# A change to a kernel

A Trainium2 kernel in raw Bass. Each change is traced through the code before it is run; then its result is given, and at the end why.

## The inputs

The reference program's inputs, by name, type and shape:

~~~text
x: float32 [32, 128, 256]
ctx_1024: float32 [32, 128, 256]
L0_xattn_Wq: float32 [256, 256]
L0_xattn_Wk: float32 [256, 256]
L0_xattn_Wv: float32 [256, 256]
L0_ffn_gamma: float32 [256]
L0_ffn_beta: float32 [256]
L0_ffn_Wr: float32 [256, 8]
L0_ffn_br: float32 [8]
L0_ffn_W1: float32 [8, 256, 1024]
L0_ffn_b1: float32 [8, 1024]
L0_ffn_W2: float32 [8, 1024, 256]
L0_ffn_b2: float32 [8, 256]
L1_xattn_Wq: float32 [256, 256]
L1_xattn_Wk: float32 [256, 256]
L1_xattn_Wv: float32 [256, 256]
L1_xattn_Wo: float32 [256, 256]
L1_xattn_pre_g: float32 [256]
L1_xattn_pre_b: float32 [256]
L1_xattn_ln_g: float32 [256]
L1_xattn_ln_b: float32 [256]
L1_ffn_gate_w: float32 [256, 8]
L1_ffn_gate_b: float32 [8]
L1_ffn_expert_w: float32 [8, 256, 256]
L1_ffn_expert_b: float32 [8, 256]
L2_ffn_Wr: float32 [256, 8]
L2_ffn_W1: float32 [8, 256, 1024]
L2_ffn_W2: float32 [8, 1024, 256]
L3_xattn_Wq: float32 [256, 256]
L3_xattn_Wkv: float32 [256, 512]
L3_xattn_Wo: float32 [256, 256]
L3_xattn_rel_bias: float32 [32, 16]
L3_ffn_gate: float32 [256, 8]
L3_ffn_W1: float32 [8, 256, 512]
L3_ffn_b1: float32 [8, 512]
L3_ffn_W2: float32 [8, 512, 256]
L3_ffn_b2: float32 [8, 256]
~~~

## The kernel

This version passes the check below. Parts that the changes do not touch are left out, as marked.

~~~python
from contextlib import ExitStack, contextmanager
import concourse.bass as bass
from concourse import mybir
F32 = mybir.dt.float32
F32R = mybir.dt.float32r
I32 = mybir.dt.int32
U32 = mybir.dt.uint32
ALU = mybir.AluOpType
ACT = mybir.ActivationFunctionType
AX = mybir.AxisListType
P = 128
D = 256
DC = D // P
S = 32
E = 8
BANK = 512
EPS = 1e-5
LAYERS = 4
BLK = 512
BT = BLK // P
SLOTS_TOP2 = 2 * S * P + E * BLK
CAP = S * P // E
FAR = 1 << 20
RING = 4
class Signal:
    def __init__(self, sem):
        self.sem = sem
        self.base = 0
    def at(self, n):
        return self.base + n
    def advance(self, n):
        self.base += n
class Signals:
# ... lines 34 to 39 stand in the diff
        self.cn_ready = Signal(sem("cn_ready"))
        self.st_ready = Signal(sem("st_ready"))
        self.xs_ready = Signal(sem("xs_ready"))
        self.rs_ready = Signal(sem("rs_ready"))
        self.filled = Signal(sem("filled"))
# ... lines 45 to 52 left out
        self.q_ready = Signal(sem("q_ready"))
        self.av_done = Signal(sem("av_done"))
        self.o_read = Signal(sem("o_read"))
# ... lines 56 to 59 left out
        self.s_done = Signal(sem("s_done"))
        self.nm_ready = Signal(sem("nm_ready"))
        self.ac_ready = Signal(sem("ac_ready"))
# ... lines 63 to 79 left out
        self.pool_chain = Signal(sem("pool_chain"))
        self.dve_chain = Signal(sem("dve_chain"))
        self.passed = Signal(sem("passed"))
        self.rows = [Signal(sem(f"rows{j}")) for j in range(RING)]
        self.ring = [Signal(sem(f"ring{j}")) for j in range(RING)]
class Mem:
    pass
class Chain:
    def __init__(self, eng, steps):
        self.eng, self.sem, self.count = eng, steps.sem, steps.base
        self.steps, self.i, self.per = steps, None, 0
    def link(self, ins, apart=None):
        self.count += 1
        ins.then_inc(self.sem, 1)
        self.eng.wait_ge(self.sem, self.count if self.i is None else self.i * self.per + self.count)
        if apart:
            self.eng.sem_inc(apart.sem, 1)
# ... lines 97 to 105 left out
    def close(self):
        self.steps.base = self.count
def past(n):
    return isinstance(n, int) and n <= 0
def tile(buf, i):
    return buf[:, bass.ds(i, 1), :].rearrange("p a d -> p (a d)")
def cols(buf, i):
    return buf[:, bass.ds(i, 1)]
# ... lines 114 to 116 left out
def rounds(eng, lo, hi, step):
    with eng.Fori(lo // step, (hi - lo + step - 1) // step + lo // step) as r:
        yield r * step + lo % step
# ... lines 120 to 126 left out
def attention(nc, m, l):
# ... lines 128 to 134 left out
    ctx = ExitStack()
    with ctx:
        def sb(name, shape, dt=F32):
            return ctx.enter_context(nc.sbuf_tensor(f"{name}_{l}", shape, dt))
# ... lines 139 to 159 left out
        on = sb("on", [P, D])
# ... lines 161 to 168 left out
        def run(eng, body, chain=None, per=0):
# ... lines 170 to 188 left out
        def chunks(bank):
            return bank[:, :].rearrange("p (j c) -> p j c", c=P)
        block = ctx.enter_context(nc.Block())
        @block.sync
        def _(sp):
            sp.dma_start(wq[:, :, :], m.d["wq"][l]).then_inc(g.w_in.sem, 16)
# ... lines 195 to 212 stand in the diff
            tt = nc.gpsimd.tensor_tensor
            def body(n, u):
                pool.wait_ge(g.st_ready.sem, g.st_ready.at(n + 1))
                c.link(tt(rs[u][:, 4:5], mv[u][:, 1:2], m.eps[:, 0:1], ALU.add))
                if l != 1:
                    tt(rs[u][:, 0:1], rs[u][:, 4:5], m.half[:, 0:1], ALU.pow).then_inc(g.rs_ready.sem, 1)
                    return
                c.link(tt(rs[u][:, 0:1], rs[u][:, 4:5], m.half[:, 0:1], ALU.pow))
                c.link(tt(rs[u][:, 1:2], rs[u][:, 0:1], rs[u][:, 0:1], ALU.mult))
                c.link(tt(rs[u][:, 1:2], rs[u][:, 1:2], mv[u][:, 1:2], ALU.mult))
                c.link(tt(rs[u][:, 1:2], rs[u][:, 1:2], m.eps[:, 0:1], ALU.add))
                c.link(tt(rs[u][:, 2:3], rs[u][:, 1:2], m.half[:, 0:1], ALU.pow))
                c.link(tt(rs[u][:, 0:1], rs[u][:, 0:1], rs[u][:, 2:3], ALU.mult))
                c.link(tt(rs[u][:, 4:5], mv[u][:, 3:4], m.eps[:, 0:1], ALU.add))
                tt(rs[u][:, 3:4], rs[u][:, 4:5], m.half[:, 0:1], ALU.pow).then_inc(g.rs_ready.sem, 1)
            with rounds(pool, 0, S, 2) as n:
# ... lines 229 to 232 left out
            c.close()
        @block.vector
        def _(dve):
            c = Chain(dve, g.dve_chain)
# ... lines 237 to 240 left out
            def spread(k):
                src = bankA[:, k * P:(k + 1) * P].unsqueeze(1).broadcast_to([P, HP, P])
                if l == 0:
                    return v.scalar_tensor_tensor(kT[:, k, :, :], src, 0.0, bc(mask, P), ALU.max, ALU.mult)
                return v.tensor_tensor(kT[:, k, :, :], src, bc(mask, P), ALU.mult)
            def copy(dst, src):
                if l == 0:
# ... lines 248 to 253 stand in the diff
                c.link(v.bn_stats(st[u][:, 0:6], tile(m.x, n)), apart=g.passed)
# ... lines 255 to 260 stand in the diff
                if ahead == 2:
                    stats(n + 1, 1 - u)
                if front:
                    if l == 2:
                        dve.wait_ge(g.ctx_in[1 - u].sem, context(f, 1 - u))
# ... lines 266 to 278 left out
                if ahead:
# ... lines 280 to 286 left out
                    v.tensor_scalar(xs[:, :], tile(m.x, n), mv[u][:, 0:1], rs[u][:, 0:1], ALU.subtract, ALU.mult
                                    ).then_inc(g.xs_ready.sem, 1)
                if back:
# ... lines 290 to 299 left out
                    if l == 1:
                        v.tensor_tensor(tile(m.xn, b).rearrange("p (h d) -> p h d", h=H), heads[:, :, 0:DH],
                                        bc(rd[:, :], DH), ALU.mult).then_inc(g.o_read.sem, 1)
                    elif l == 3:
                        v.tensor_tensor(on[:, :].rearrange("p (h d) -> p h d", h=H), heads[:, :, 0:DH],
                                        bc(rd[:, :], DH), ALU.mult).then_inc(g.o_read.sem, 1)
                    else:
                        c.link(v.tensor_tensor(on[:, :].rearrange("p (h d) -> p h d", h=H), heads[:, :, 0:DH],
                                               bc(rd[:, :], DH), ALU.mult))
                        v.tensor_tensor(tile(m.x, b), tile(m.x, b), on[:, :], ALU.add).then_inc(g.o_read.sem, 1)
                if ahead and l == 0:
                    dve.wait_ge(g.tr_done.sem, g.tr_done.at(n + 1))
                    v.tensor_copy(acT[:, :, :], chunks(bankA)).then_inc(g.ac_ready.sem, 1)
                if front:
                    for i in range(G):
                        dve.wait_ge(g.s_done.sem, g.s_done.at(G * f + i + 1))
# ... lines 316 to 326 left out
                        ins.then_inc(g.nm_ready.sem, 1)
# ... lines 328 to 330 left out
        def _(act):
            nc.scalar.preload_act_table(ACT.Exp)
            def body(t, u, back, front, ahead, out):
                b, f, n = t, t + 1, t + 2
                def outputs():
                    act.wait_ge(g.ot_tr.sem, g.ot_tr.at(b + 1))
                    nc.scalar.activation(oT[:, :, :], bankT[:, 0:D].rearrange("p (k c) -> p k c", k=2),
                                         ACT.Copy).then_inc(g.ot_ready.sem, 1)
                if back:
# ... lines 340 to 347 left out
                    nc.scalar.activation(oF[:, :, :], chunks(bankO)[:, 0:G, :], ACT.Copy).then_inc(g.of_ready.sem, 1)
                if ahead and l in (1, 3):
# ... lines 350 to 358 left out
                    ins.then_inc(g.ac_ready.sem, 1)
                if front:
                    for i in range(G):
                        act.wait_ge(g.nm_ready.sem, g.nm_ready.at(G * f + i + 1))
# ... lines 363 to 375 left out
        def _(pe):
# ... lines 377 to 389 left out
            def body(t, u, back, front, ahead, out):
                o, b, f, n = t - 1, t, t + 1, t + 2
                if front:
                    if l == 2:
                        pe.wait_ge(g.xs_ready.sem, g.xs_ready.at(f + 1))
# ... lines 395 to 397 left out
                    else:
                        pe.wait_ge(g.ac_ready.sem, g.ac_ready.at(f + 1))
# ... lines 400 to 416 left out
                if back:
                    for i in range(G):
                        q = G * b + i
                        pe.wait_ge(g.ex_ready.sem, g.ex_ready.at(q + 1))
                        if i == 0 and not past(b) and not (l == 3 and out):
                            pe.wait_ge(g.o_read.sem, g.o_read.at(b))
# ... lines 423 to 435 left out
                if ahead and l != 2:
                    pe.wait_ge(g.xs_ready.sem, g.xs_ready.at(n + 1))
# ... lines 438 to 453 left out
                if front:
                    if l == 2 or not ahead:
                        pe.wait_ge(g.k_ready.sem, g.k_ready.at(f + 1))
                    for i in range(G):
                        k, r = divmod(4 * i, HP)
                        mm(bankR[i][:, :], qT[:, k, :], kT[:, k, r:r + 4, :].rearrange("p j c -> p (j c)"),
                           start=True, stop=True).then_inc(g.s_done.sem, 1)
                if back and l == 3:
                    pe.wait_ge(g.o_read.sem, g.o_read.at(b + 1))
                    flip(bankT, on, DC).then_inc(g.ot_tr.sem, 1)
            run(pe, body)
    for signal, n in ((g.w_in, 16 * NW), (g.ctx_in[0], 8 * S), (g.ctx_in[1], 8 * S), (g.tr_done, S * (l != 2)), (g.cn_ready, S * (l == 1)),
                      (g.st_ready, S), (g.rs_ready, S), (g.xs_ready, S), (g.t_done, G * S), (g.ex_ready, G * S),
                      (g.pt_ready, G * S), (g.q_done, S), (g.av_done, G * S), (g.o_read, S), (g.of_ready, S), (g.bt_done, S),
                      (g.ot_tr, S * (l == 3)), (g.ot_ready, S * (l == 3)), (g.y_done, S * (l == 3)),
                      (g.y_read, S * (l == 3)), (g.s_done, G * S), (g.nm_ready, G * S), (g.ac_ready, S * (l != 2)),
                      (g.k_done, S), (g.k_ready, S), (g.v_ready, S)):
        signal.advance(n)
def gates(nc, m, l):
    g = m.sig
    ctx = ExitStack()
    with ctx:
        def sb(name, shape, dt=F32):
            return ctx.enter_context(nc.sbuf_tensor(f"{name}_g{l}", shape, dt))
# ... lines 478 to 486 left out
        block = ctx.enter_context(nc.Block())
# ... lines 488 to 494 left out
        def _(sp):
            sp.dma_start(wr[:, :, :], m.d["wr"][l]).then_inc(g.w_in.sem, 16)
        @block.gpsimd
        def _(pool):
# ... lines 499 to 502 left out
            pool.wait_ge(g.st_ready.sem, g.st_ready.at(1))
# ... lines 504 to 514 left out
        def _(dve):
# ... lines 516 to 524 left out
            dve.sem_inc(g.st_ready.sem, 1)
            dve.wait_ge(g.rs_ready.sem, g.rs_ready.at(1))
            def logits(n, i):
                dve.wait_ge(g.s_done.sem, g.s_done.at(n + 1))
                v.tensor_copy(tile(m.lg, n), lg[i][:, 0:E]).then_inc(g.q_ready.sem, 1)
            def body(n, i):
# ... lines 531 to 536 left out
                if l == 0:
                    c.link(v.tensor_scalar(xr[i][:, :], tile(m.x, n), mean, rstd, ALU.subtract, ALU.mult))
                    v.tensor_scalar(xs[i][:, :], xr[i][:, :], rs[:, 1, bass.ds(n, 1)], None, ALU.mult
                                    ).then_inc(g.xs_ready.sem, 1)
                    v.tensor_tensor(tile(m.x, n), tile(m.x, n), xr[i][:, :], ALU.add)
                else:
                    v.tensor_scalar(xs[i][:, :], tile(m.x, n), mean, rstd, ALU.subtract, ALU.mult
                                    ).then_inc(g.xs_ready.sem, 1)
                if not past(n - 1):
# ... lines 546 to 549 left out
            with rounds(dve, 2, S, 2) as n:
                c.enter(n, 2, PER)
                for i in range(2):
                    body(n + i, i)
            c.leave(S, 2)
            for i in range(2):
                logits(S - 2 + i, i)
# ... lines 557 to 562 stand in the diff
                    nc.scalar.activation(tile(m.xn, n), xs[i][:, :], ACT.Copy).then_inc(g.v_ready.sem, 1)
                act.wait_ge(g.tr_done.sem, g.tr_done.at(n + 1))
                if not past(n - 1):
                    act.wait_ge(g.s_done.sem, g.s_done.at(n - 1))
                src = tr[i][:, 0:D].rearrange("p (k c) -> p k c", k=DC)
# ... lines 568 to 571 left out
                else:
                    if l == 1:
                        nc.scalar.activation(tile(m.xn, n), tr[i][:, 0:D], ACT.Copy)
                    ins = nc.scalar.activation(xT[i][:, :, :], src, ACT.Copy)
                ins.then_inc(g.ac_ready.sem, 1)
            pairs(act, body)
        @block.tensor
        def _(pe):
            pe.wait_ge(g.w_in.sem, g.w_in.at(16))
            def transposes(n, i):
                pe.wait_ge(g.xs_ready.sem, g.xs_ready.at(n + 1))
                if not past(n - 1):
                    pe.wait_ge(g.ac_ready.sem, g.ac_ready.at(n - 1))
# ... lines 585 to 587 left out
            def logits(n, i):
                pe.wait_ge(g.ac_ready.sem, g.ac_ready.at(n + 1))
                if not past(n - 1):
                    pe.wait_ge(g.q_ready.sem, g.q_ready.at(n - 1))
# ... lines 592 to 594 left out
                ins.then_inc(g.s_done.sem, 1)
# ... lines 596 to 604 left out
    for signal, n in ((g.w_in, 16), (g.st_ready, 1), (g.rs_ready, 1), (g.s_done, S), (g.q_ready, S),
                      (g.xs_ready, S), (g.tr_done, S), (g.v_ready, S * (l != 1)), (g.ac_ready, S)):
        signal.advance(n)
def route(nc, m, l):
    g = m.sig
    TOP = 1 if l == 2 else 2
    ctx = ExitStack()
    with ctx:
        def sb(name, shape, dt=F32):
            return ctx.enter_context(nc.sbuf_tensor(f"{name}_r{l}", shape, dt))
        br = sb("br", [P, E])
        pr = sb("pr", [P, S, E])
        left = sb("left", [P, S, E])
# ... lines 618 to 632 left out
        block = ctx.enter_context(nc.Block())
        @block.sync
        def _(sp):
            sp.dma_start(br[:, :], m.d["rbias"][l]).then_inc(g.w_in.sem, 16)
        @block.scalar
        def _(act):
            act.wait_ge(g.xs_ready.sem, g.xs_ready.at(1))
            nc.scalar.activation(pr[:, :, :], a[:, :, :], ACT.Exp).then_inc(g.pt_ready.sem, 1)
        @block.tensor
        def _(pe):
            pe.wait_ge(g.nm_ready.sem, g.nm_ready.at(1))
            flat = ohs[:, :, :].rearrange("p s e -> p (s e)")
            nc.tensor.matmul(bankA[:, 0:S * E], m.before[:, :], flat, start=True, stop=True)
            nc.tensor.matmul(bankB[:, 0:S * E], m.ones[:, :], flat, start=True, stop=True).then_inc(g.s_done.sem, 1)
        @block.vector
        def _(dve):
# ... lines 649 to 655 left out
            v.tensor_tensor(a[:, :, :], a[:, :, :], bc(red[:, :], E), ALU.subtract).then_inc(g.xs_ready.sem, 1)
# ... lines 657 to 676 left out
            ins.then_inc(g.nm_ready.sem, 1)
# ... lines 678 to 683 left out
            dve.wait_ge(g.s_done.sem, g.s_done.at(1))
# ... lines 685 to 718 left out
            for i in range(TOP):
                c.link(v.tensor_tensor(dst[:, :, :], oh[i][:, :, :], pos[:, :, :], ALU.mult))
                c.link(v.tensor_reduce(red[:, :], dst[:, :, :], op=ALU.add, axis=AX.X))
                if l == 2:
# ... lines 723 to 727 left out
                    c.link(v.tensor_copy(m.slot[0][:, :], red[:, :]))
                else:
                    c.link(v.tensor_copy(m.take[i][:, :], red[:, :]))
                    c.link(v.tensor_copy(m.slot[i][:, :], red[:, :]))
            c.close()
    for signal, n in ((g.w_in, 16), (g.xs_ready, 1), (g.pt_ready, 1), (g.nm_ready, 1), (g.s_done, 1)):
        signal.advance(n)
def scatter(nc, m, l):
    g = m.sig
    TOP = 1 if l == 2 else 2
    NS = E * CAP if l == 2 else SLOTS_TOP2
    ctx = ExitStack()
    with ctx:
        row = [ctx.enter_context(nc.sbuf_tensor(f"row{j}_s{l}", [P, D], F32)) for j in range(RING)]
        idx = [ctx.enter_context(nc.sbuf_tensor(f"idx{j}_s{l}", [P, 2], I32)) for j in range(RING)]
        block = ctx.enter_context(nc.Block())
        def lap(eng, body):
            for j in range(RING):
                body(j, j)
# ... lines 747 to 773 stand in the diff
                        m.d["slots"][0:NS, :], bass.IndirectOffsetOnAxis(ap=idx[j][:, i:i + 1].bitcast(U32), axis=0),
                        row[j][:, :], None, bounds_check=NS - 1, oob_is_err=False).then_inc(g.rows[j].sem, 16)
# ... lines 776 to 783 stand in the diff
    g = m.sig
    F = {0: 1024, 2: 1024, 3: 512}[l]
    FC = F // P
    NB = E if l == 2 else 24
    WIDTH = DC * F + FC + FC * D
    ctx = ExitStack()
    with ctx:
        def sb(name, shape, dt=F32):
            return ctx.enter_context(nc.sbuf_tensor(f"{name}_e{l}", shape, dt))
        w = [sb(f"w{i}", [P, WIDTH]) for i in range(2)]
        b2 = [sb(f"b2{i}", [P, D]) for i in range(2)]
        w1h, w1l = sb("w1h", [P, DC, F], F32R), sb("w1l", [P, DC, F], F32R)
        w2h, w2l = sb("w2h", [P, FC, D], F32R), sb("w2l", [P, FC, D], F32R)
        xh, xl = sb("xh", [P, DC, BLK], F32R), sb("xl", [P, DC, BLK], F32R)
        hh, hl = sb("hh", [P, FC, BLK], F32R), sb("hl", [P, FC, BLK], F32R)
        free = m.xn[:, :, :].rearrange("p s d -> p (s d)")
        xb = [free[:, i * BT * D:(i + 1) * BT * D].rearrange("p (t d) -> p t d", t=BT) for i in range(2)]
        yb = [free[:, (2 + i) * BT * D:(3 + i) * BT * D].rearrange("p (t d) -> p t d", t=BT) for i in range(2)]
        xT = free[:, 4 * BT * D:4 * BT * D + DC * BLK].rearrange("p (k c) -> p k c", k=DC)
# ... lines 803 to 809 left out
        block = ctx.enter_context(nc.Block())
        def pairs(eng, body, lo=0):
# ... lines 812 to 819 left out
        def _(sp):
            def wait(signal, n):
                sp.wait_ge(signal.sem, signal.at(n))
# ... lines 823 to 828 left out
            def weights_in(n, i):
                if not past(n - 1):
                    wait(g.h_low, (n - 1) * FC)
# ... lines 832 to 834 left out
            def rows_out(n, i):
                wait(g.q_ready, 2 * (n + 1))
# ... lines 837 to 866 left out
        def _(pe):
            mm = nc.tensor.matmul
            def transposes(n, i):
                pe.wait_ge(g.rows_in[i].sem, there(g.rows_in, n, i))
                if not past(n):
                    pe.wait_ge(g.ac_ready.sem, g.ac_ready.at(2 * n))
# ... lines 873 to 883 left out
            def products(n, i, ahead):
                pe.wait_ge(g.w1_low.sem, g.w1_low.at(DC * (n + 1)))
                pe.wait_ge(g.x_low.sem, g.x_low.at(DC * (n + 1)))
                for f in range(FC):
# ... lines 888 to 891 left out
                    three(up[f % 4][:, :], [(w1h[:, k, c], w1l[:, k, c], xh[:, k, :], xl[:, k, :])
                                            for k in range(DC)]).then_inc(g.s_done.sem, 1)
                if ahead:
                    transposes(n + 1, 1 - i)
                pe.wait_ge(g.h_low.sem, g.h_low.at((n + 1) * FC))
                for h in range(2):
                    if not past(n):
                        pe.wait_ge(g.q_ready.sem, g.q_ready.at(n * 2 - 1 + h))
# ... lines 900 to 911 left out
        def _(act):
            def body(n, i):
                w1, b1, w2 = view(i)
                act.wait_ge(g.weights_in[i].sem, there(g.weights_in, n, i))
                if not past(n):
                    act.wait_ge(g.s_done.sem, g.s_done.at(n * FC))
                for k in range(DC):
                    nc.scalar.activation(w1h[:, k, :], w1[:, k, :], ACT.Copy).then_inc(g.w1_high.sem, 1)
                for k in range(DC):
# ... lines 921 to 928 left out
                    ins.then_inc(g.ac_ready.sem, 1)
                if not past(n):
                    act.wait_ge(g.v_done.sem, g.v_done.at(2 * n))
                for f in range(FC):
                    q = n * FC + f
                    nc.scalar.activation(w2h[:, f, :], w2[:, f, :], ACT.Copy).then_inc(g.w2_high.sem, 1)
                    act.wait_ge(g.s_done.sem, g.s_done.at(q + 1))
# ... lines 936 to 941 left out
        def _(dve):
# ... lines 943 to 945 left out
            def body(n, i):
# ... lines 947 to 949 left out
                for k in range(DC):
                    dve.wait_ge(g.ac_ready.sem, g.ac_ready.at(2 * n + k + 1))
                    if not past(n):
                        dve.wait_ge(g.s_done.sem, g.s_done.at(n * FC))
# ... lines 954 to 968 left out
            def add(n, i, h):
# ... lines 970 to 976 left out
                if l == 2:
                    v.tensor_copy(out, src).then_inc(g.q_ready.sem, 1)
                else:
                    v.tensor_tensor(out, src, b2[i][:, :].unsqueeze(1).broadcast_to([P, 2, D]),
                                    ALU.add).then_inc(g.q_ready.sem, 1)
# ... lines 982 to 984 left out
    for signal, n in ((g.tr_done, 2 * NB), (g.ac_ready, 2 * NB), (g.s_done, NB * FC), (g.pt_ready, NB * FC),
                      (g.v_done, 2 * NB), (g.q_ready, 2 * NB), (g.w1_high, DC * NB), (g.w1_low, DC * NB),
                      (g.x_high, DC * NB), (g.x_low, DC * NB), (g.w2_high, FC * NB), (g.h_high, FC * NB),
                      (g.h_low, FC * NB)):
        signal.advance(n)
    for i in range(2):
        for signal in (g.rows_in[i], g.weights_in[i], g.rows_out[i]):
# ... lines 992 to 994 left out
def combine(nc, m, l):
    g = m.sig
    TOP = 1 if l == 2 else 2
    NS = E * CAP if l == 2 else SLOTS_TOP2
    ctx = ExitStack()
    with ctx:
        row = [ctx.enter_context(nc.sbuf_tensor(f"row{j}_c{l}", [P, TOP, D], F32)) for j in range(RING)]
        idx = [ctx.enter_context(nc.sbuf_tensor(f"idx{j}_c{l}", [P, 2], I32)) for j in range(RING)]
        block = ctx.enter_context(nc.Block())
        def lap(eng, body):
            for j in range(RING):
                body(j, j)
            with rounds(eng, RING, S, RING) as t:
                for j in range(RING):
                    body(t + j, j)
# ... lines 1010 to 1012 left out
        def _(act):
            def body(t, j):
                if not past(t - RING + 1):
                    act.wait_ge(g.rows[j].sem, gathered(t - RING, j))
                for i in range(TOP):
                    ins = nc.scalar.activation(idx[j][:, i:i + 1], cols(m.take[i], t), ACT.Copy)
                ins.then_inc(g.xs_ready.sem, 1)
            lap(act, body)
        @block.gpsimd
        def _(pool):
            def body(t, j):
                pool.wait_ge(g.xs_ready.sem, g.xs_ready.at(t + 1))
                if not past(t - RING + 1):
                    pool.wait_ge(g.o_read.sem, g.o_read.at(t - RING + 1))
                pool.sem_inc(g.passed.sem, 1)
                for i in range(TOP):
                    nc.gpsimd.indirect_dma_start(
                        row[j][:, i, :], None, m.d["ys"][0:NS, :],
                        bass.IndirectOffsetOnAxis(ap=idx[j][:, i:i + 1].bitcast(U32), axis=0),
                        bounds_check=NS - 1, oob_is_err=False).then_inc(g.rows[j].sem, 16)
            lap(pool, body)
        @block.vector
        def _(dve):
            c = Chain(dve, g.dve_chain)
            def body(t, j):
                dve.wait_ge(g.rows[j].sem, gathered(t, j))
                for i in range(TOP):
                    ins = nc.vector.scalar_tensor_tensor(tile(m.x, t), row[j][:, i, :], cols(m.wt[i], t),
                                                         tile(m.x, t), ALU.mult, ALU.add)
                    if i + 1 < TOP:
                        c.link(ins)
                ins.then_inc(g.o_read.sem, 1)
            for j in range(RING):
                body(j, j)
            with rounds(dve, RING, S, RING) as t:
                c.enter(t, RING, TOP - 1)
                for j in range(RING):
# ... lines 1050 to 1117 stand in the diff
        g.ring[i].advance(16 * E // 2)
def mixture(nc, m):
    g = m.sig
    SE = P // E
    ctx = ExitStack()
    with ctx:
        def sb(name, shape, dt=F32):
            return ctx.enter_context(nc.sbuf_tensor(f"{name}_m", shape, dt))
# ... lines 1126 to 1128 left out
        be = sb("be", [P, SE, D])
# ... lines 1130 to 1137 left out
        tr, ys, add = m.bank[0], m.bank[2:6], m.bank[6]
        block = ctx.enter_context(nc.Block())
        @block.sync
        def _(sp):
            sp.dma_start(br[:, :], m.d["rbias"][1]).then_inc(g.w_in.sem, 16)
            sp.dma_start(we[:, :, :], m.d["we1"]).then_inc(g.weights_in[0].sem, 16)
            sp.wait_ge(g.filled.sem, g.filled.at(1))
            for s in range(SE):
                sp.dma_start(be[s * E:(s + 1) * E, s, :], m.d["be1"]).then_inc(g.rows_in[0].sem, 16)
        @block.scalar
        def _(act):
            act.wait_ge(g.weights_in[0].sem, g.weights_in[0].at(16))
            for k in range(DC):
                nc.scalar.activation(weh[:, k, :], we[:, k, :], ACT.Copy).then_inc(g.w1_high.sem, 1)
            act.wait_ge(g.st_ready.sem, g.st_ready.at(1))
            nc.scalar.activation(pr[:, :, :], a[:, :, :], ACT.Exp).then_inc(g.pt_ready.sem, 1)
        @block.vector
        def _(dve):
            c = Chain(dve, g.dve_chain)
            v = nc.vector
            v.memset(be[:, :, :], 0.0).then_inc(g.filled.sem, 1)
# ... lines 1159 to 1161 left out
            v.tensor_tensor(a[:, :, :], a[:, :, :], bc(red[:, :], E), ALU.subtract).then_inc(g.st_ready.sem, 1)
# ... lines 1163 to 1166 left out
            def split(n, i):
                if not past(n - 1):
                    dve.wait_ge(g.s_done.sem, g.s_done.at(4 * (n - 1)))
# ... lines 1170 to 1184 left out
            dve.sem_inc(g.nm_ready.sem, 1)
            def body(n, i, last=False):
                if not last:
                    split(n + 1, 1 - i)
                for q in range(4):
                    dve.wait_ge(g.s_done.sem, g.s_done.at(4 * n + q + 1))
# ... lines 1191 to 1213 left out
        def _(pe):
            mm = nc.tensor.matmul
            pe.wait_ge(g.w1_low.sem, g.w1_low.at(DC))
            def body(n, i, half):
                pe.wait_ge(g.x_low.sem, g.x_low.at(n + 1))
                for q in range(4):
# ... lines 1220 to 1227 left out
                    ins.then_inc(g.s_done.sem, 1)
                if isinstance(n, int) and n == 0:
                    pe.wait_ge(g.nm_ready.sem, g.nm_ready.at(1))
# ... lines 1231 to 1249 left out
    for signal, n in ((g.w_in, 16), (g.weights_in[0], 16), (g.filled, 1), (g.st_ready, 1), (g.pt_ready, 1),
                      (g.w1_high, DC), (g.w1_low, DC), (g.x_low, S), (g.nm_ready, 1), (g.nm_tr, 1),
                      (g.qa_ready, 1), (g.s_done, 4 * S), (g.k_ready, 4 * S), (g.y_done, S), (g.y_read, S),
                      (g.rows_in[0], 16 * SE)):
        signal.advance(n)
def after_attention1(nc, m):
    g = m.sig
    ctx = ExitStack()
    with ctx:
        def sb(name, shape, dt=F32):
            return ctx.enter_context(nc.sbuf_tensor(f"{name}_a1", shape, dt))
# ... lines 1261 to 1269 left out
        block = ctx.enter_context(nc.Block())
# ... lines 1271 to 1277 left out
        def _(sp):
            sp.dma_start(wo[:, :, :], m.d["wo"][1]).then_inc(g.w_in.sem, 16)
            sp.dma_start(gb[:, :, :], m.d["ln1"].rearrange("a d -> (a d)").partition_broadcast(P)
                         .rearrange("p (a d) -> p a d", a=2)).then_inc(g.w_in.sem, 16)
        @block.gpsimd
        def _(pool):
            c = Chain(pool, g.pool_chain)
            tt = nc.gpsimd.tensor_tensor
            with pool.Fori(0, S) as n:
                c.enter(n, 0, 1)
                pool.wait_ge(g.st_ready.sem, g.st_ready.at(n + 1))
                c.link(tt(rs[:, 4:5], mv[:, 1:2], m.eps[:, 0:1], ALU.add))
                tt(rs[:, 0:1], rs[:, 4:5], m.half[:, 0:1], ALU.pow).then_inc(g.rs_ready.sem, 1)
            c.leave(S)
            c.close()
        @block.vector
        def _(dve):
# ... lines 1295 to 1297 left out
            def ahead(n, i):
                c.link(v.bn_stats(st[:, 0:6], tile(m.xn, n)), apart=g.passed)
                v.bn_aggr(mv[:, 0:2], st[:, 0:6]).then_inc(g.st_ready.sem, 1)
            def norm(n, i):
# ... lines 1302 to 1306 left out
                v.tensor_tensor(xs[i][:, :], xs[i][:, :], gb[:, 1, :], ALU.add).then_inc(g.xs_ready.sem, 1)
            def body(n, i, last=False):
                if not last:
                    ahead(n + 1, 1 - i)
                c.link(v.tensor_tensor(tile(m.x, n), tile(m.x, n), xs[i][:, :], ALU.add))
                if not last:
                    norm(n + 1, 1 - i)
                dve.wait_ge(g.pt_ready.sem, g.pt_ready.at(n + 1))
                v.tensor_tensor(tile(m.x, n), tile(m.x, n), ge[i][:, :], ALU.add).then_inc(g.o_read.sem, 1)
            ahead(0, 0)
            norm(0, 0)
            dve.wait_ge(g.xs_ready.sem, g.xs_ready.at(1))
            body(0, 0)
            with rounds(dve, 1, S - 1, 2) as n:
                c.enter(n, 1, 4)
                for i in range(2):
                    dve.wait_ge(g.xs_ready.sem, g.xs_ready.at(n + i + 1))
                    body(n + i, 1 - i)
            c.leave(S - 1, 2)
            dve.wait_ge(g.xs_ready.sem, g.xs_ready.at(S))
# ... lines 1327 to 1329 left out
        def _(pe):
            pe.wait_ge(g.w_in.sem, g.w_in.at(32))
            def body(n, i):
                pe.wait_ge(g.xs_ready.sem, g.xs_ready.at(n + 1))
                for k in range(DC):
                    ins = nc.tensor.transpose(tr[:, k * P:(k + 1) * P], xs[i][:, k * P:(k + 1) * P], m.ident[:, :])
                ins.then_inc(g.tr_done.sem, 1)
                pe.wait_ge(g.ac_ready.sem, g.ac_ready.at(n + 1))
                if not past(n - 1):
                    pe.wait_ge(g.pt_ready.sem, g.pt_ready.at(n - 1))
                for k in range(DC):
                    ins = nc.tensor.matmul(yy[i][:, 0:D], oT[:, k, :], wo[:, k, :], start=(k == 0), stop=(k == DC - 1))
                ins.then_inc(g.y_done.sem, 1)
            pairs(pe, body)
        @block.scalar
        def _(act):
            nc.scalar.preload_act_table(ACT.Gelu)
            def body(n, i):
                act.wait_ge(g.tr_done.sem, g.tr_done.at(n + 1))
                if not past(n):
                    act.wait_ge(g.y_done.sem, g.y_done.at(n))
                nc.scalar.activation(oT[:, :, :], tr[:, 0:D].rearrange("p (k c) -> p k c", k=2), ACT.Copy
                                     ).then_inc(g.ac_ready.sem, 1)
                act.wait_ge(g.y_done.sem, g.y_done.at(n + 1))
                if not past(n - 1):
                    act.wait_ge(g.o_read.sem, g.o_read.at(n - 1))
                nc.scalar.activation(ge[i][:, :], yy[i][:, 0:D], ACT.Gelu).then_inc(g.pt_ready.sem, 1)
            pairs(act, body)
    for signal, n in ((g.w_in, 32), (g.st_ready, S), (g.rs_ready, S), (g.xs_ready, S), (g.tr_done, S),
                      (g.ac_ready, S), (g.y_done, S), (g.pt_ready, S), (g.o_read, S)):
        signal.advance(n)
def bias_tables(nc, m):
# ... lines 1362 to 1364 left out
    with ExitStack() as ctx:
# ... lines 1366 to 1370 left out
        block = ctx.enter_context(nc.Block())
        @block.sync
        def _(sp):
            sp.dma_start(rel[:, :], m.d["rel"]).then_inc(g.w_in.sem, 16)
            sp.dma_start(of[:, :], m.d["bucket"]).then_inc(g.w_in.sem, 16)
            sp.dma_start(flip[:, :], m.d["flip"]).then_inc(g.w_in.sem, 16)
            sp.wait_ge(g.q_ready.sem, g.q_ready.at(1))
            sp.dma_start(m.d["lines"].ap(), lines[:, :]).then_inc(g.w_in.sem, 16)
            sp.wait_ge(g.w_in.sem, g.w_in.at(64))
            for i in range(2):
                sp.dma_start(back[:, i, :, :], bass.AP(tensor=m.d["lines"], offset=i * D, ap=[[1, P], [2 * D, H], [1, P]])
                             ).then_inc(g.lines_in.sem, 16)
        @block.tensor
        def _(pe):
            pe.wait_ge(g.w_in.sem, g.w_in.at(48))
            nc.tensor.matmul(m.bank[0][0:H, :], rel[:, :], of[:, :], start=True, stop=True).then_inc(g.q_done.sem, 1)
            pe.wait_ge(g.lines_in.sem, g.lines_in.at(32))
            for n in range(HH):
                nc.tensor.matmul(m.bank[n][:, :], flip[:, :],
                                 back[:, :, :, :].rearrange("p i h k -> p (i h k)")[:, n * BANK:(n + 1) * BANK],
                                 start=True, stop=True).then_inc(g.q_done.sem, 1)
        @block.vector
        def _(dve):
            dve.wait_ge(g.q_done.sem, g.q_done.at(1))
            nc.vector.tensor_copy(lines[:, :], m.bank[0][0:H, :]).then_inc(g.q_ready.sem, 1)
            for n in range(HH):
                dve.wait_ge(g.q_done.sem, g.q_done.at(n + 2))
                nc.vector.tensor_copy(m.xn[:, 2 * n:2 * n + 2, :].rearrange("p a d -> p (a d)"), m.bank[n][:, :])
    g.w_in.advance(64)
    g.lines_in.advance(32)
    g.q_done.advance(1 + HH)
# ... lines 1402 to 1421 stand in the diff
            for e in range(E):
                nc.vector.memset(m.down[:, e:e + 1], float(E - e))
                nc.vector.memset(m.first[:, e:e + 1], float(e * CAP))
        @block.gpsimd
        def _(pool):
            nc.gpsimd.memset(m.before[:, :], 1.0).then_inc(g.pool_chain.sem, 1)
# ... lines 1428 to 1438 stand in the diff
        @block.sync
        def _(sp):
            sp.dma_start(m.d["out"].rearrange("s p d -> p s d"), m.x[:, :, :]).then_inc(g.w_in.sem, 16)
            sp.wait_ge(g.w_in.sem, g.w_in.at(16))
    g.w_in.advance(16)
def build_program(nc, d, stages=range(8)):
    m = Mem()
    m.d = d
    with ExitStack() as ctx:
        def sb(name, shape, dt=F32):
            return ctx.enter_context(nc.sbuf_tensor(name, shape, dt))
        m.x = sb("x_rows", [P, S, D])
        m.xn = sb("xn_rows", [P, S, D])
        m.ident = sb("ident", [P, P])
        m.ones = sb("ones", [P, P])
# ... lines 1454 to 1456 left out
        m.bank = [ctx.enter_context(nc.psum_tensor(f"bank{i}", [P, BANK], F32)) for i in range(8)]
        m.sig = Signals(lambda name: ctx.enter_context(nc.semaphore(name)))
        m.before = sb("before", [P, P])
# ... lines 1460 to 1462 left out
        m.wt = [sb(f"wt{i}", [P, S]) for i in range(2)]
        m.slot = [sb(f"slot{i}", [P, S], I32) for i in range(2)]
        m.take = [sb(f"take{i}", [P, S], I32) for i in range(2)]
        m.owner = sb("owner", [P, 24], I32)
        d["slots"] = nc.dram_tensor("slots", (SLOTS_TOP2, D), F32, kind="Internal").ap()
# ... lines 1468 to 1476 stand in the diff
                    bias_tables(nc, m)
                attention(nc, m, l)
                if l == 1:
                    after_attention1(nc, m)
            if 2 * l + 1 in stages:
                gates(nc, m, l)
                if l == 1:
                    mixture(nc, m)
                else:
                    route(nc, m, l)
# ... lines 1487 to 1493 stand in the diff
    def rows(w):
        return w.reshape(-1, P, w.shape[-1]).transpose(1, 0, 2)
    eye = np.eye(D, dtype=np.float32)
    wkv = i["L3_xattn_Wkv"]
    wq = np.stack([rows(i["L0_xattn_Wq"].T), rows(i["L1_xattn_Wq"]), rows(eye), rows(i["L3_xattn_Wq"])])
    wk = np.stack([rows(i["L0_xattn_Wk"].T), rows(i["L1_xattn_Wk"]), rows(eye), rows(wkv[:, :D])])
    wv = np.stack([rows(i["L0_xattn_Wv"].T), rows(i["L1_xattn_Wv"]), rows(eye), rows(wkv[:, D:])])
    wo = np.stack([rows(eye), rows(i["L1_xattn_Wo"]), rows(eye), rows(i["L3_xattn_Wo"])])
# ... lines 1502 to 1510 left out
    wr = np.stack([rows(i[n]) for n in ("L0_ffn_Wr", "L1_ffn_gate_w", "L2_ffn_Wr", "L3_ffn_gate")])
# ... lines 1512 to 1539 left out
~~~

## The check

Each version is built for the chip and then run in the instruction-level simulator with its race detector on. The run must end, and the outputs must be finite and agree with the reference within bounds. A version can fail by a data race, a semaphore race, a deadlock, NaN or inf, wrong values, a read of memory that it has not written, or a refusal by the build. The simulator fills memory that was never written with NaN and refuses most reads of bytes that still belong to an earlier tile.

## Change 1, to the kernel above

~~~diff
--- before.py
+++ after.py
@@ -34,6 +34,7 @@
     def __init__(self, sem):
         self.w_in = Signal(sem("w_in"))
         self.ctx_in = [Signal(sem(f"ctx_in{i}")) for i in range(2)]
+        self.x_in = [Signal(sem(f"x_in{i}")) for i in range(2)]
         self.zeroed = Signal(sem("zeroed"))
         self.lines_in = Signal(sem("lines_in"))
         self.tr_done = Signal(sem("tr_done"))
@@ -195,18 +196,25 @@
             sp.dma_start(wk[:, :, :], m.d["wk"][l]).then_inc(g.w_in.sem, 16)
             sp.dma_start(wv[:, :, :], m.d["wv"][l]).then_inc(g.w_in.sem, 16)
             sp.dma_start(wo[:, :, :], m.d["wo"][l]).then_inc(g.w_in.sem, 16)
-            def body(n, u):
+            def body(n, u, more=True):
                 if not past(n - 1):
                     for signal in {1: (g.tr_done, g.cn_ready), 2: (g.v_ready, g.k_done)}.get(l, (g.tr_done,)):
                         sp.wait_ge(signal.sem, signal.at(n - 1))
                         sp.sem_inc(g.passed.sem, 1)
                 sp.dma_start(cx[u][:, :], m.d["ctx"][bass.ds(n, 1)].rearrange("s p d -> p (s d)")
                              ).then_inc(g.ctx_in[u].sem, 16)
+                if l == 0 and more:
+                    if isinstance(n, int) and n == 1:
+                        sp.wait_ge(g.st_ready.sem, g.st_ready.at(1))
+                    sp.dma_start(tile(m.x, n + 1), m.d["x"][bass.ds(n + 1, 1)].rearrange("s p d -> p (s d)")
+                                 ).then_inc(g.x_in[1 - u].sem, 16)
             for n in range(2):
                 body(n, n)
-            with rounds(sp, 2, S, 2) as n:
+            with rounds(sp, 2, S - 2, 2) as n:
                 for u in range(2):
                     body(n + u, u)
+            for u in range(2):
+                body(S - 2 + u, u, more=(u == 0))
         @block.gpsimd
         def _(pool):
             c = Chain(pool, g.pool_chain)
@@ -248,6 +256,8 @@
                     return v.tensor_scalar(dst, src, 0.0, None, ALU.max)
                 return v.tensor_copy(dst, src)
             def stats(n, u):
+                if l == 0:
+                    dve.wait_ge(g.x_in[u].sem, g.x_in[u].at(16) + (n - u) * 8)
                 if l == 1:
                     dve.wait_ge(g.ctx_in[u].sem, context(n, u))
                     v.bn_stats(st[u][:, 6:12], cx[u][:, :])
@@ -255,6 +265,8 @@
                 if l == 1:
                     v.bn_aggr(mv[u][:, 2:4], st[u][:, 6:12])
                 v.bn_aggr(mv[u][:, 0:2], st[u][:, 0:6]).then_inc(g.st_ready.sem, 1)
+            if l == 0:
+                dve.wait_ge(g.filled.sem, g.filled.at(0))
             stats(0, 0)
             def body(t, u, back, front, ahead, out):
                 o, b, f, n = t - 1, t, t + 1, t + 2
@@ -557,6 +569,8 @@
             c.close()
         @block.scalar
         def _(act):
+            if l == 0:
+                act.wait_ge(g.zeroed.sem, g.zeroed.at(0))
             def body(n, i):
                 if l != 1:
                     act.wait_ge(g.xs_ready.sem, g.xs_ready.at(n + 1))
@@ -747,27 +761,21 @@
             with rounds(eng, RING, S, RING) as t:
                 for j in range(RING):
                     body(t + j, j)
+        if l == 0:
+            biases_of_layer0(nc, m, block, ctx)
         @block.scalar
         def _(act):
             def body(t, j):
                 if not past(t - RING + 1):
                     act.wait_ge(g.rows[j].sem, g.rows[j].at(16 * TOP) + (t - j - RING) * (16 * TOP // RING))
+                for i in range(TOP):
+                    nc.scalar.activation(idx[j][:, i:i + 1], cols(m.slot[i], t), ACT.Copy)
                 nc.scalar.activation(row[j][:, :], tile(m.xn, t), ACT.Copy).then_inc(g.ac_ready.sem, 1)
             lap(act, body)
-        @block.vector
-        def _(dve):
-            def body(t, j):
-                if not past(t - RING + 1):
-                    dve.wait_ge(g.rows[j].sem, g.rows[j].at(16 * TOP) + (t - j - RING) * (16 * TOP // RING))
-                for i in range(TOP):
-                    ins = nc.vector.tensor_copy(idx[j][:, i:i + 1], cols(m.slot[i], t))
-                ins.then_inc(g.xs_ready.sem, 1)
-            lap(dve, body)
         @block.gpsimd
         def _(pool):
             def body(t, j):
                 pool.wait_ge(g.ac_ready.sem, g.ac_ready.at(t + 1))
-                pool.wait_ge(g.xs_ready.sem, g.xs_ready.at(t + 1))
                 pool.sem_inc(g.passed.sem, 1)
                 for i in range(TOP):
                     nc.gpsimd.indirect_dma_start(
@@ -776,8 +784,7 @@
             lap(pool, body)
             for j in range(RING):
                 pool.wait_ge(g.rows[j].sem, g.rows[j].at(16 * TOP * S // RING))
-    for signal, n in ((g.ac_ready, S), (g.xs_ready, S)):
-        signal.advance(n)
+    g.ac_ready.advance(S)
     for j in range(RING):
         g.rows[j].advance(16 * TOP * S // RING)
 def experts(nc, m, l):
@@ -1050,68 +1057,73 @@
                     body(t + j, j)
             c.leave(S, RING)
             c.close()
-    for signal, n in ((g.xs_ready, S), (g.o_read, S)):
+        if l == LAYERS - 1:
+            @block.sync
+            def _(sp):
+                out = m.d["out"].rearrange("(n t) p d -> n p t d", t=RING)
+                for n in range(S // RING):
+                    sp.wait_ge(g.o_read.sem, g.o_read.at((n + 1) * RING))
+                    sp.dma_start(out[n], m.x[:, n * RING:(n + 1) * RING, :]).then_inc(g.w_in.sem, 16)
+                sp.wait_ge(g.w_in.sem, g.w_in.at(16 * S // RING))
+    for signal, n in ((g.xs_ready, S), (g.o_read, S), (g.w_in, 16 * S // RING * (l == LAYERS - 1))):
         signal.advance(n)
     for j in range(RING):
         g.rows[j].advance(16 * TOP * S // RING)
-def biases_of_layer0(nc, m):
+def biases_of_layer0(nc, m, block, ctx):
     g = m.sig
     F = 1024
     FC = F // P
     B1 = DC * F
-    ctx = ExitStack()
-    with ctx:
-        def sb(name, shape, dt=F32):
-            return ctx.enter_context(nc.sbuf_tensor(f"{name}_b0", shape, dt))
-        w = [sb(f"w{i}", [P, FC + FC * D]) for i in range(2)]
-        left = [sb(f"left{i}", [P, FC, E]) for i in range(2)]
-        b2 = sb("b2", [E, D])
-        r = sb("r", [E, D])
-        s = sb("s", [E, D])
-        out = sb("out", [E, D])
-        block = ctx.enter_context(nc.Block())
-        @block.sync
-        def _(sp):
-            sp.dma_start(b2[:, :], m.d["b20"]).then_inc(g.w_in.sem, 16)
-            for e in range(E):
-                if e >= 2:
-                    sp.wait_ge(g.s_done.sem, g.s_done.at(e - 1))
-                sp.dma_start(w[e % 2][:, :], m.d["exp0"][e, :, B1:]).then_inc(g.ring[e % 2].sem, 16)
-            sp.wait_ge(g.nm_ready.sem, g.nm_ready.at(1))
-            sp.dma_start(m.d["add0"], out[:, :]).then_inc(g.w_in.sem, 16)
-            sp.wait_ge(g.w_in.sem, g.w_in.at(32))
-        @block.vector
-        def _(dve):
-            c = Chain(dve, g.dve_chain)
-            v = nc.vector
-            for i in range(2):
-                c.link(v.memset(left[i][:, :, :], 0.0))
-            for e in range(E):
-                dve.wait_ge(g.ring[e % 2].sem, g.ring[e % 2].at(16 * (e // 2 + 1)))
-                if e >= 2:
-                    dve.wait_ge(g.s_done.sem, g.s_done.at(e - 1))
-                    c.link(v.memset(left[e % 2][:, :, e - 2:e - 1], 0.0))
-                v.tensor_scalar(left[e % 2][:, :, e:e + 1], w[e % 2][:, 0:FC].unsqueeze(2), 0.0, None, ALU.max
-                                ).then_inc(g.xs_ready.sem, 1)
-            dve.wait_ge(g.w_in.sem, g.w_in.at(16))
-            dve.wait_ge(g.s_done.sem, g.s_done.at(E))
-            c.link(v.tensor_copy(r[:, :], m.bank[0][0:E, 0:D]))
-            v.tensor_tensor(s[:, :], r[:, :], b2[:, :], ALU.add).then_inc(g.q_ready.sem, 1)
-            dve.wait_ge(g.s_done.sem, g.s_done.at(E + 1))
-            v.tensor_tensor(out[:, :], m.bank[1][0:E, 0:D], r[:, :], ALU.subtract).then_inc(g.nm_ready.sem, 1)
-            c.close()
-        @block.tensor
-        def _(pe):
-            for e in range(E):
-                pe.wait_ge(g.xs_ready.sem, g.xs_ready.at(e + 1))
-                for f in range(FC):
-                    ins = nc.tensor.matmul(m.bank[0][0:E, 0:D], left[e % 2][:, f, :],
-                                           w[e % 2][:, FC + f * D:FC + (f + 1) * D],
-                                           start=(e == 0 and f == 0), stop=(e == E - 1 and f == FC - 1))
-                ins.then_inc(g.s_done.sem, 1)
-            pe.wait_ge(g.q_ready.sem, g.q_ready.at(1))
-            nc.tensor.matmul(m.bank[1][0:E, 0:D], m.ones[0:E, 0:E], s[:, :], start=True, stop=True
-                             ).then_inc(g.s_done.sem, 1)
+    def sb(name, shape, dt=F32):
+        return ctx.enter_context(nc.sbuf_tensor(f"{name}_b0", shape, dt))
+    w = [sb(f"w{i}", [P, FC + FC * D]) for i in range(2)]
+    left = [sb(f"left{i}", [P, FC, E]) for i in range(2)]
+    b2 = sb("b2", [E, D])
+    r = sb("r", [E, D])
+    s = sb("s", [E, D])
+    out = sb("out", [E, D])
+    @block.sync
+    def _(sp):
+        sp.dma_start(b2[:, :], m.d["b20"]).then_inc(g.w_in.sem, 16)
+        for e in range(E):
+            if e >= 2:
+                sp.wait_ge(g.s_done.sem, g.s_done.at(e - 1))
+            sp.dma_start(w[e % 2][:, :], m.d["exp0"][e, :, B1:]).then_inc(g.ring[e % 2].sem, 16)
+        sp.wait_ge(g.nm_ready.sem, g.nm_ready.at(1))
+        sp.dma_start(m.d["add0"], out[:, :]).then_inc(g.w_in.sem, 16)
+        sp.wait_ge(g.w_in.sem, g.w_in.at(32))
+    @block.vector
+    def _(dve):
+        c = Chain(dve, g.dve_chain)
+        v = nc.vector
+        for i in range(2):
+            c.link(v.memset(left[i][:, :, :], 0.0))
+        for e in range(E):
+            dve.wait_ge(g.ring[e % 2].sem, g.ring[e % 2].at(16 * (e // 2 + 1)))
+            if e >= 2:
+                dve.wait_ge(g.s_done.sem, g.s_done.at(e - 1))
+                c.link(v.memset(left[e % 2][:, :, e - 2:e - 1], 0.0))
+            v.tensor_scalar(left[e % 2][:, :, e:e + 1], w[e % 2][:, 0:FC].unsqueeze(2), 0.0, None, ALU.max
+                            ).then_inc(g.xs_ready.sem, 1)
+        dve.wait_ge(g.w_in.sem, g.w_in.at(16))
+        dve.wait_ge(g.s_done.sem, g.s_done.at(E))
+        c.link(v.tensor_copy(r[:, :], m.bank[0][0:E, 0:D]))
+        v.tensor_tensor(s[:, :], r[:, :], b2[:, :], ALU.add).then_inc(g.q_ready.sem, 1)
+        dve.wait_ge(g.s_done.sem, g.s_done.at(E + 1))
+        v.tensor_tensor(out[:, :], m.bank[1][0:E, 0:D], r[:, :], ALU.subtract).then_inc(g.nm_ready.sem, 1)
+        c.close()
+    @block.tensor
+    def _(pe):
+        for e in range(E):
+            pe.wait_ge(g.xs_ready.sem, g.xs_ready.at(e + 1))
+            for f in range(FC):
+                ins = nc.tensor.matmul(m.bank[0][0:E, 0:D], left[e % 2][:, f, :],
+                                       w[e % 2][:, FC + f * D:FC + (f + 1) * D],
+                                       start=(e == 0 and f == 0), stop=(e == E - 1 and f == FC - 1))
+            ins.then_inc(g.s_done.sem, 1)
+        pe.wait_ge(g.q_ready.sem, g.q_ready.at(1))
+        nc.tensor.matmul(m.bank[1][0:E, 0:D], m.ones[0:E, 0:E], s[:, :], start=True, stop=True
+                         ).then_inc(g.s_done.sem, 1)
     for signal, n in ((g.w_in, 32), (g.s_done, E + 1), (g.nm_ready, 1), (g.xs_ready, E), (g.q_ready, 1)):
         signal.advance(n)
     for i in range(2):
@@ -1402,20 +1414,23 @@
     g.q_ready.advance(1)
 def load(nc, m):
     g = m.sig
+    ROWS = 16 * P
     with nc.Block() as block:
         @block.sync
         def _(sp):
-            sp.dma_start(m.x[:, :, :], m.d["x"].rearrange("s p d -> p s d")).then_inc(g.w_in.sem, 16)
             sp.dma_start(m.vec[:, :], m.d["vec"]).then_inc(g.w_in.sem, 16)
             sp.dma_start(m.ident[:, :], m.d["ident"]).then_inc(g.w_in.sem, 16)
-            sp.wait_ge(g.pool_chain.sem, g.pool_chain.at(2))
-            with sp.Fori(0, SLOTS_TOP2 // (4 * BLK)) as n:
-                sp.dma_start(m.d["slots"].rearrange("(n p t) d -> n p (t d)", p=P, t=16)[bass.ds(n, 1)]
-                             .rearrange("a p w -> (a p) w"), m.zero[:, :]).then_inc(g.zeroed.sem, 16)
-            sp.wait_ge(g.zeroed.sem, 16 * SLOTS_TOP2 // (4 * BLK))
-            sp.wait_ge(g.w_in.sem, g.w_in.at(48))
+            sp.dma_start(m.x[:, 0, :], m.d["x"][0]).then_inc(g.x_in[0].sem, 16)
+            sp.wait_ge(g.w_in.sem, g.w_in.at(32))
+        @block.scalar
+        def _(act):
+            act.wait_ge(g.filled.sem, g.filled.at(1))
+            for n in range(SLOTS_TOP2 // ROWS):
+                act.dma_start(m.d["slots"].rearrange("(n p t) d -> n p (t d)", p=P, t=16)[n],
+                              m.xn[:, 0:16, :].rearrange("p a d -> p (a d)")).then_inc(g.zeroed.sem, 16)
         @block.vector
         def _(dve):
+            nc.vector.memset(m.xn[:, 0:16, :], 0.0).then_inc(g.filled.sem, 1)
             nc.vector.memset(m.ones[:, :], 1.0).then_inc(g.filled.sem, 1)
             nc.vector.memset(m.eps[:, :], EPS).then_inc(g.filled.sem, 1)
             nc.vector.memset(m.half[:, :], -0.5).then_inc(g.filled.sem, 1)
@@ -1428,11 +1443,10 @@
             pool.wait_ge(g.pool_chain.sem, g.pool_chain.at(1))
             nc.gpsimd.affine_select(out=m.before[:, :], in_=m.before[:, :], compare_op=ALU.is_gt, fill=0.0,
                                     base=0, pattern=[[1, P]], channel_multiplier=-1)
-            nc.gpsimd.memset(m.zero[:, :], 0.0).then_inc(g.pool_chain.sem, 1)
-    g.w_in.advance(48)
-    g.filled.advance(3)
-    g.pool_chain.advance(2)
-    g.zeroed.advance(16 * SLOTS_TOP2 // (4 * BLK))
+    g.w_in.advance(32)
+    g.filled.advance(4)
+    g.pool_chain.advance(1)
+    g.zeroed.advance(16 * SLOTS_TOP2 // ROWS)
 def store(nc, m):
     g = m.sig
     with nc.Block() as block:
@@ -1468,9 +1482,7 @@
         d["ys"] = nc.dram_tensor("ys", (SLOTS_TOP2, D), F32, kind="Internal").ap()
         d["add0"] = nc.dram_tensor("add0", (E, D), F32, kind="Internal").ap()
         d["lines"] = nc.dram_tensor("lines", (16, 2 * D), F32, kind="Internal")
-        with nc.sbuf_tensor("zero", [P, 4096], F32) as m.zero:
-            load(nc, m)
-        biases_of_layer0(nc, m)
+        load(nc, m)
         for l in range(LAYERS):
             if 2 * l in stages:
                 if l == 3:
@@ -1487,7 +1499,8 @@
                     scatter(nc, m, l)
                     experts(nc, m, l)
                     combine(nc, m, l)
-        store(nc, m)
+        if 2 * LAYERS - 1 not in stages:
+            store(nc, m)
 def _host(inputs):
     import numpy as np
     i = {k: np.asarray(v) for k, v in inputs.items()}
~~~

### Trace

1. The diff, hunk by hunk.
   - `Signals`: new `x_in[0..1]`.
   - `attention` sync: `body` gains `more` and, for l == 0, a DMA of x row tile n+1 into `m.x` on `x_in[1-u]`. The loop stops at S-2, with two peeled trips.
   - `stats`: a wait on `x_in[u]`. Before `stats(0, 0)`, a wait on `filled.at(0)`.
   - `gates` scalar: wait on `zeroed.at(0)` for l == 0.
   - `scatter`: idx copies move from vector to scalar, `xs_ready` goes, and `biases_of_layer0` joins the l == 0 block.
   - `combine`: a sync program stores `out` for the last layer.
   - `biases_of_layer0`: takes `block, ctx`, body otherwise the same.
   - `load`: loads only x tile 0 and zeroes `slots` from `m.xn[:, 0:16, :]` on the scalar queue. `m.zero` goes.
   - `build_program`: the early bias call goes and `store` becomes conditional.

2. Load, counts. Vector increments `filled` four times: `xn`, `ones`, `eps`, `half`; `g.filled.advance(4)` agrees. Scalar waits `filled.at(1)` = 1. Could a later memset supply that 1? The Trainium skill's PSUM page says VectorE's queue is strict FIFO, and the `xn` memset is first, so its increment comes first. SLOTS_TOP2 = 2·32·128 + 8·512 = 12288 and ROWS = 2048, so there are 6 DMAs and `zeroed` reaches 96, as advanced. Each is [128, 4096] on both sides. `w_in` now gets 32 from `vec` and `ident`, and 32 is waited and advanced. `pool_chain` loses its second increment together with `advance(1)` and the removed sync wait. Counts close.

3. Zero DMAs outlive the load block. Which printed access meets `m.xn` or `slots` next? In attention 0 the printed `m.xn` write stands under `if l == 1`; the left-out lines cannot be judged. `bias_tables` runs at l == 3. Gates 0 writes `tile(m.xn, n)` on scalar, now behind `act.wait_ge(g.zeroed.sem, g.zeroed.at(0))`, which is 96, the full total. A full total cannot be met by a mixture of partial completions. The scatter into `slots` is issued after `ac_ready` from that same scalar stream. Closed by the 96.

4. x tiles, trip by trip. Load puts x[0] on `x_in[0]`. Sync n=0 sends x[1] to `x_in[1]`. n=1 waits `st_ready.at(1)` and sends x[2] to `x_in[0]`. The loop is Fori(1, 15), n = 2..28 with n+1 up to 29. Then body(30) sends x[31] to `x_in[1]`, and body(31) sends nothing. Tiles 1 to 31 each come once, on the semaphore of their parity. Waits are 16 + (n-u)·8: 16 for n = 0 and 1, 32 for n = 2, 144 for n = 16, 256 for n = 30 and 31. Each semaphore receives 16 DMAs, 256. The arithmetic matches.

5. Can two x DMAs on one semaphore be in flight and fool a wait? The DMA page of the Trainium skill warns of exactly this mixture.
   - x[2] against x[0]: `st_ready` 1 comes from `bn_aggr` of tile 0, behind the x[0] wait. Ordered.
   - x[3] against x[1]: body(2) waits `tr_done.at(1)`. Transposing tile 0 needs `xs_ready` 1, and vector runs `if ahead == 2: stats(n + 1, 1 - u)` before writing xs of n, so the x[1] wait has passed.
   - In general, x[n+1] follows `tr_done` n-1, thus tile n-2's xs, thus the wait for x[n-1] with the same parity. At n = 30, x[31] follows the wait for x[29].
   
   Ordered throughout.

6. Could the load stall vector for ever? `stats(n+1)` in the body for n needs x[n+1], which needs `tr_done` n-1. The previous vector body ended `dve.wait_ge(g.tr_done.sem, g.tr_done.at(n + 1))` with its own n one lower, so `tr_done` is already n. For the first trips x[1] and x[2] need only tile 0's stats. There is no cycle. `m.x` is read by xs and by the residual add only after `stats` of the same tile on the same engine, so nothing printed reads an unfilled tile. The new `filled.at(0)` wait is 4, already reached in load.

7. Scatter idx on scalar. `idx` is int32 from int32 `m.slot` through ACT Copy. The engine computes in fp32, slots stay below 12288 and FAR is 2^20, both exact. `combine` uses the same form on `m.take`. Does `ac_ready` on the row copy cover the idx copies before it? ScalarE's queue is strict FIFO and the increment sits on the last of the three. Reuse at t = 4, j = 0: scalar waits `rows[0]` at 32 for TOP = 2, both indirect DMAs of tile 0, before either idx or row is rewritten. At t = 28 the wait is 32 + 24·8 = 224, seven laps of 32. For TOP = 1 the first value is 16 and the step 4. Removing pool's `xs_ready` wait goes with removing its producer and its advance.

8. Bias work inside the scatter block. Its programs are sync, vector and tensor; scatter now has only scalar and gpsimd, so no engine has two programs. Its semaphores (`w_in`, `ring`, `s_done`, `xs_ready`, `q_ready`, `nm_ready`, `dve_chain`) are disjoint from scatter's `rows`, `ac_ready`, `passed`. Banks 0 and 1 have no other user there. `add0` is finished by `sp.wait_ge(g.w_in.sem, g.w_in.at(32))` before the experts block. Its reader is in left-out lines; the printed `b2` addition in `experts` is the natural place.

9. The advances now run while the block is still open. Would `at()` see the moved base? Only if engine functions were traced at block exit instead of at decoration. That is builder behaviour; no printed line shows deferred tracing, so no fault rests on it. Added space is 2·8224 + 512 + 4·1024 bytes, about 21 KiB beside scatter's small rows, while experts 0 alone holds far more. `r`, `s`, `out` and `left` are written before being read, as before.

10. Final store in combine. Groups n = 0..7 wait `o_read.at(4)`, 8, up to 32. The increment is on each tile's last vector add, so four tiles are complete. Both sides are [128, 4, 256]. The DMAs give 8·16 = 128, waited in full and advanced by 128 only for l == 3. Later vector work touches other tiles. `store` is skipped because stage 7 is present.

11. Operand legality: the scalar queue may issue DMAs, no new DMA touches PSUM, and the x loads use the same row form as `ctx`, with a register-indexed SBUF tile.

12. Weighing: no fault was found. The riskiest new access is the streamed load of `m.x` on two alternating semaphores. It is closed by `stats(n + 1, 1 - u)` standing before xs of n together with the `tr_done.at(n - 1)` wait, and by `st_ready.at(1)` at n = 1. What remains is the unseen use of `m.xn` in attention 0 and when the builder traces. The forecast is a pass.

Verdict before the run: it passes the check (chance of passing: 80 in 100).

### Result

The version passed the check.

## Why change 1 passed

A near version failed with a semaphore race:

~~~text
SemaphoreRace: SP (I-117) increments semaphore 103:x_in0 from 16 to 32 and is not ordered after DVE (I-205)'s wait for it >= 16, which can be met by SP (I-54) (incremented it to 16) and also by this update: on hardware the wait may pass after either.
~~~

From that version to this one:

~~~diff
--- before.py
+++ after.py
@@ -205,4 +205,6 @@
                              ).then_inc(g.ctx_in[u].sem, 16)
                 if l == 0 and more:
+                    if isinstance(n, int) and n == 1:
+                        sp.wait_ge(g.st_ready.sem, g.st_ready.at(1))
                     sp.dma_start(tile(m.x, n + 1), m.d["x"][bass.ds(n + 1, 1)].rearrange("s p d -> p (s d)")
                                  ).then_inc(g.x_in[1 - u].sem, 16)
~~~

The easiest place to break was `x_in[0]` at the start. `load` sends x[0] on it and waits only for `w_in` at 32. Attention's sync body for n = 1 then sends x[2] on the same semaphore, raising it from 16 to 32. That body skips the `tr_done` wait, because `past(0)` is true. So only `sp.wait_ge(g.st_ready.sem, g.st_ready.at(1))` holds x[2] back. `st_ready` 1 comes from tile 0's `bn_aggr`, which follows vector's wait for `x_in[0]` at 16.

The near version lacks that wait. Its message says SP (I-117) raises `x_in0` from 16 to 32 without being ordered after DVE (I-205)'s wait for 16, which SP (I-54) also meets. By the code these are the x[2] DMA, `stats(0, 0)` and the load of x[0].

The rule behind the message, for DMAs on one semaphore as here: a DMA's increment that a wait for at least a count did not count must be ordered after that wait or after the increments that the wait counted. Here the x[2] DMA was ordered after neither. The DMA page gives the matching chip hazard, two DMAs in flight on one semaphore; on the chip this is not run.

Later tiles are held by `tr_done.at(n - 1)`: x[n+1] follows tile n-2's xs, which follows `stats(n - 1)` and its wait on the same parity.

The trace in hindsight. The forecast was right. Step 5 decided it, naming the `st_ready` wait for x[2] and the `tr_done` chain for the rest; its chain takes `ahead == 2` from the left-out `run`.

Step 6 is false in "The previous vector body ended" with the `tr_done` wait: an `if front:` block with `s_done` waits follows it. Its conclusion stands, since that wait still precedes the next body. Its x[1] needs not even tile 0's stats, because sync's body for n = 0 sends it without a wait.

Step 3 rested on left-out attention lines for `m.xn`, step 8 on a guess about the reader of `add0`. Step 9 left the builder's tracing time open. The pass settles these for the simulator only. Steps 2 and 7 lean on strict FIFO queues for completion order, which a simulator pass does not prove on the chip.

To carry over. When a bulk load is split into DMAs on alternating semaphores, check that each DMA is ordered after the wait for the previous one on the same semaphore, or after the previous one's increment, especially in first trips where a `past` guard skips the usual wait.
